# A change to a kernel

A Trainium2 kernel in raw Bass. Each change is traced through the code before it is run; then its result is given, and at the end why.

## The inputs

From the reference program:

~~~python
kernel_name = 'mk_conv_attn_hybrid_d4_conv_nchw128_5daa79'
~~~

The reference program's inputs, by name, type and shape:

~~~text
x: float32 [4, 128, 48, 48]
L0_conv_ln1_g: float32 [128]
L0_conv_ln1_b: float32 [128]
L0_conv_in_proj_w: float32 [512, 128]
L0_conv_conv_w: float32 [256, 1, 3, 3]
L0_conv_conv_b: float32 [256]
L0_conv_x_proj_w: float32 [4, 40, 256]
L0_conv_dt_w: float32 [4, 256, 8]
L0_conv_dt_b: float32 [4, 256]
L0_conv_A_logs: float32 [4, 256, 16]
L0_conv_Ds: float32 [4, 256]
L0_conv_outn_g: float32 [256]
L0_conv_outn_b: float32 [256]
L0_conv_out_proj_w: float32 [128, 256]
L1_conv_w_off: float32 [27, 128, 3, 3]
L1_conv_b_off: float32 [27]
L1_conv_weight: float32 [128, 128, 3, 3]
L1_conv_gamma: float32 [128]
L1_conv_beta: float32 [128]
L1_conv_run_mean: float32 [128]
L1_conv_run_var: float32 [128]
L2_attn_tok_W: float32 [128, 128]
L2_attn_tok_b: float32 [128]
L2_attn_ln1_g: float32 [8, 128]
L2_attn_ln1_b: float32 [8, 128]
L2_attn_Wq: float32 [8, 128, 128]
L2_attn_bq: float32 [8, 128]
L2_attn_Wk: float32 [8, 128, 128]
L2_attn_bk: float32 [8, 128]
L2_attn_Wv: float32 [8, 128, 128]
L2_attn_bv: float32 [8, 128]
L2_attn_Wo: float32 [8, 128, 128]
L2_attn_bo: float32 [8, 128]
L2_attn_ln2_g: float32 [8, 128]
L2_attn_ln2_b: float32 [8, 128]
L2_attn_W1: float32 [8, 128, 512]
L2_attn_b1: float32 [8, 512]
L2_attn_W2: float32 [8, 512, 128]
L2_attn_b2: float32 [8, 128]
L2_attn_proj: float32 [8, 44, 16]
L2_attn_enc_lin_W: float32 [128, 10]
L2_attn_enc_lin_b: float32 [10]
L2_attn_dec_lin_W: float32 [10, 128]
L2_attn_dec_lin_b: float32 [128]
L2_ffn_gate_w: float32 [64, 128]
L2_ffn_gate_b: float32 [64]
L2_ffn_weight1: float32 [64, 129, 512]
L2_ffn_weight2: float32 [64, 513, 128]
L3_attn_qkv_w: float32 [384, 128]
L3_attn_qkv_b: float32 [384]
L3_attn_out_w: float32 [128, 128]
L3_attn_out_b: float32 [128]
L3_ffn_gate_w: float32 [64, 128]
L3_ffn_gate_b: float32 [64]
L3_ffn_weight1: float32 [64, 129, 512]
L3_ffn_weight2: float32 [64, 513, 128]
~~~

## The kernel

This version passes the check below. Parts that the changes do not touch are left out, as marked.

~~~python
import numpy as np
import concourse.bass as bass
from concourse import mybir
from contextlib import ExitStack
F32 = mybir.dt.float32
BF16 = mybir.dt.bfloat16
I32 = mybir.dt.int32
U32 = mybir.dt.uint32
ALU = mybir.AluOpType
ACT = mybir.ActivationFunctionType
AX = mybir.AxisListType
TABLE = "natural_log_exp_and_others"
B, C, HH, WW = 4, 128, 48, 48
# ... lines 14 to 28 left out
    def put(self, kind, *key):
        self.total[kind] = self.total.get(kind, 0) + 1
        self.rank[kind, key] = self.total[kind]
        self.order.append((kind, key))
    def upto(self, kind, *key):
        return self.rank[kind, key]
# ... lines 35 to 39 left out
    def __init__(self, ph, cost, hop=.2):
        self.ph, self.cost, self.hop = ph, cost, hop
# ... lines 42 to 44 left out
        return (kind, key) in self.ready
    def put(self, kind, *key, us=None):
        self.ph.put(kind, *key)
        engine, usual = self.cost[kind]
        self.free[engine] = max(self.now[0], self.free[engine]) + (usual if us is None else us)
        self.now[0] = self.ready[kind, key] = self.free[engine] + self.hop
# ... lines 51 to 82 left out
def layer0(nc, A, X, K):
    ph = Phase(nc, "a")
    S, upto = ph.sem, ph.upto
    N, CS, BP = 16, 480, 256
# ... lines 87 to 92 left out
    col = ph.sb("col", [128, 2 + 2 * (1 + 9 + 4 + 2)])
# ... lines 94 to 100 left out
    sel = ph.sb("sel", [96, 32], BF16)
# ... lines 102 to 139 left out
    NU, UB = len(units), 20
    G = NU * N
# ... lines 142 to 160 left out
    def edge(t, g, other=False):
# ... lines 162 to 165 left out
    banks, freed, bank = [((), k) for k in range(8)], {}, {}
    crowded = [False]
# ... lines 168 to 170 left out
        crowded[0] = True
    def take(kind, *key):
        while not banks or crowded[0]:
            yield
        crowded[0] = True
        freed[kind, key], bank[kind, key] = banks.pop(0)
        ph.put(kind, *key)
    def give(taker, *signals):
        banks.append((signals, bank[taker]))
    def one_by_one(*jobs):
        for job in jobs:
            yield from job
# ... lines 183 to 224 left out
    def norm(b, c, halves=one_by_one):
# ... lines 226 to 230 left out
        give(("f_var", (b, c)), ("f_ln", 5 * b + c + 1))
# ... lines 232 to 234 left out
        give(("f_centre", (b, c)), ("f_norm", 5 * b + c + 1))
        yield
        yield from halves(front_in(b, 0, c), front_in(b, 1, c))
    def gate(b, c, halves=one_by_one):
        yield from halves(front_z(b, 0, c), front_z(b, 1, c))
        ph.put("z_store", b, c)
    def convs(b, c, halves=one_by_one):
        yield from halves(conv(b, 0, c), conv(b, 1, c))
    def front(b, first=0):
        for c in range(first, 5):
            yield from norm(b, c)
            yield from gate(b, c)
            if c > first:
# ... lines 248 to 254 stand in the diff
            yield from take("b_centre", k)
            yield
            yield from take("b_var", k)
            yield
            ph.put("b_rstd", k)
            give(("b_var", (k,)), ("b_ln", k + 1))
            yield
            yield
            ph.put("b_norm", k)
            give(("b_centre", (k,)), ("b_norm", k + 1))
            yield
            yield from take("b_out", k)
            yield
            ph.put("b_res", k)
            give(("b_out", (k,)), ("b_res", k + 1))
            yield
    def proj(u):
# ... lines 272 to 282 left out
        give(("px", (u,)), ("px_low", u + 1))
        yield
        for h in range(2):
            k = 2 * u + h
            yield from take("dt", u, h)
            crowded[0] = False
# ... lines 289 to 292 left out
            yield
            yield
# ... lines 295 to 300 stand in the diff
        if k // 9 < B - 1:
            return UB * (k // 9 + 1) - 1
        return NU - 1 - piece_of(k) * BP // CS
# ... lines 304 to 309 stand in the diff
        yield from convs(0, 0, both)
        yield from proj(0)
# ... lines 312 to 333 left out
    drain(first_maps())
# ... lines 335 to 345 left out
    for g in range(G):
# ... lines 347 to 365 left out
        if (g + AHEAD) % 2:
            p = (g + AHEAD) // 2 + NB
            if p < G // 2:
                while ("b_store", (2 * p // N,)) not in ph.rank:
                    crowded[0] = False
# ... lines 371 to 373 left out
        crowded[0] = n in (8, 10)
        next(nxt, None)
        while n == N - AHEAD - 1 and next(nxt, "end") != "end":
            crowded[0] = False
            further()
        for k in range(6 if u == 0 and not ready_for(1) else 4 if not ready_for(4) else 2 if u < 4 or UB <= u and u % UB < 5 and n % 2 else 1):
            crowded[0] = crowded[0] and ready_for(1) and k != (1 if ready_for(4) else 2)
            further()
    ph.put("c_spread", G - 1)
    ph.put("add", G - 2)
    ph.put("hc", G - 1)
    ph.put("add", G - 1)
    ph.put("y_out", NU - 1)
# ... lines 387 to 392 stand in the diff
        return places[bank[kind, key]]
    def silu_bank(what, key):
# ... lines 395 to 399 left out
    def piece(c):
        return slice(piece_of(c) * BP, piece_of(c) * BP + BP)
    def wait_lent(eng, place):
        for name, value in lent[place]:
            eng.wait_ge(S(name), value)
    with nc.Block() as block:
        @block.sync
        def _(sy):
            for dst, src in ((w_is[:, :], A["a_in"]), (col[:, :], A["a_col"]), (sel0[:, :], A["sel0"]),
                             (al[:, :, :, :], A["a_al"]), (w_x[:, :, :, :], A["a_x"]), (w_dt[:, :, :], A["a_dt"]),
                             (w_ob[:, :, :], A["a_o"])):
                sy.dma_start(dst, src).then_inc(S("load"), 16)
            for b in range(1, B):
                sy.dma_start(X[:, b * L:(b + 1) * L], A["x"][b]).then_inc(S("rest"), 16)
            for kind, key in ph.order:
# ... lines 415 to 419 left out
                elif kind == "b_centre":
# ... lines 421 to 424 left out
                    if k:
                        sy.wait_ge(S("b_out"), k)
                        sy.wait_ge(S("b_gate"), k)
                    sy.dma_start(szi, sz_dram[b, :, :, piece(k)]).then_inc(S("szi"), 16)
# ... lines 429 to 443 left out
        def _(pe):
# ... lines 445 to 450 left out
            pe.wait_ge(S("load"), 112)
# ... lines 452 to 455 left out
            for kind, key in ph.order:
# ... lines 457 to 459 left out
                if kind == "f_centre":
# ... lines 461 to 463 left out
                    mm(wait_bank(kind, key)[:, 0:CHUNK[c][1]], K["cj128"], xs(b, c)).then_inc(S(kind), 1)
                elif kind == "f_var":
# ... lines 466 to 468 left out
                    mm(p[:, 0:CHUNK[c][1]], K["j128"], sqf[:, 0:CHUNK[c][1]]).then_inc(S(kind), 1)
# ... lines 470 to 478 left out
                elif kind == "conv":
# ... lines 480 to 486 left out
                    for t in range(t0, min(t0 + 2, 9)):
                        dy, dx = t // 3, t % 3
# ... lines 489 to 500 left out
                elif kind == "b_var":
# ... lines 502 to 505 left out
                    mm(p[:, 0:BP], K["j256"], sq[:, 1, :], False, True).then_inc(S(kind), 1)
# ... lines 507 to 546 left out
                elif kind == "c_spread":
# ... lines 548 to 551 left out
                    if g:
                        pe.wait_ge(S("hc"), g)
# ... lines 554 to 557 left out
                elif kind == "add":
# ... lines 559 to 565 left out
                    pe.wait_ge(S("hc"), g + 1)
# ... lines 567 to 581 left out
        def _(v):
            steps = 0
            def chained(ins):
                nonlocal steps
                steps += 1
                ins.then_inc(S("chain"), 1)
                v.wait_ge(S("chain"), steps)
            v.memset(fb[96:105, :], 1.0).then_inc(S("padded"), 1)
            v.memset(less1[:, :], -1.0).then_inc(S("padded"), 1)
            v.wait_ge(S("load"), 112)
            v.tensor_copy(sel[:, :], sel0[:, 0:32]).then_inc(S("made"), 1)
            v.tensor_copy(nsel[:, :], sel0[0:64, 32:128]).then_inc(S("made"), 1)
            v.wait_ge(S("in_bias"), 1)
            v.tensor_scalar(w_is[:, :], w_is[:, :], lng, None, ALU.mult).then_inc(S("made"), 1)
            v.tensor_scalar(cj256[:, :], ident, -1.0 / 256, None, ALU.add).then_inc(S("made"), 1)
            v.tensor_scalar(nj256[:, :], K["j256"], -1.0, None, ALU.mult).then_inc(S("made"), 1)
            for h in range(2):
                v.tensor_scalar(w_og[:, h, :], w_ob[:, h, :], og[:, h, :], None, ALU.mult).then_inc(S("made"), 1)
                v.wait_ge(S("made"), 6 + 13 * h)
                v.tensor_scalar(w_ob[:, h, :], w_ob[:, h, :], ob[:, h, :], None, ALU.mult).then_inc(S("made"), 1)
                v.tensor_scalar(nbias[:, h:h + 1], convb[:, h, :], -1.0, None, ALU.mult).then_inc(S("made"), 1)
                for t in range(9):
                    v.tensor_scalar(cdiag[:, h, t, :], ident, convw[:, h, t:t + 1], None, ALU.mult).then_inc(S("made"), 1)
                chained(v.tensor_reduce(dsum[:, h:h + 1], Ds[:, h, :], AX.X, ALU.add))
                v.tensor_scalar(ddiag[:, h, :], ident, dsum[:, h:h + 1], None, ALU.mult).then_inc(S("made"), 1)
            chained(v.tensor_copy(bin_[:, :], pC[:, 1:8:2]))
            v.tensor_scalar(nbias[:, 2:4], bin_[:, 2:4], -1.0, None, ALU.mult).then_inc(S("made"), 1)
            v.wait_ge(S("a_exp"), 1)
            v.tensor_scalar(al[:, :, :, :], al[:, :, :, :], -1.0, None, ALU.mult).then_inc(S("made"), 1)
            v.wait_ge(S("made"), 5 + 2 * 13 + 2)
            v.wait_ge(S("padded"), 3)
            v.sem_inc(S("prepared"), 1)
            for kind, key in ph.order:
# ... lines 615 to 628 left out
                elif kind == "b_norm":
                    k = key[0]
                    v.wait_ge(S("b_rstd"), k + 1)
                    if k:
                        v.wait_ge(S("b_out"), k)
                    if k % 9 == 0:
                        v.wait_ge(S("z_stored"), 80 * min(k // 9 + 2, B))
                    v.tensor_tensor(t1, taken("b_centre", key).rearrange("p (j c) -> p j c", j=2),
                                    rs[:, 0:BP].unsqueeze(1).broadcast_to([128, 2, BP]), ALU.mult).then_inc(S(kind), 1)
                elif kind == "b_res":
                    k = key[0]
                    x = X[:, k // 9 * L:(k // 9 + 1) * L][:, piece(k)]
                    v.wait_ge(S("b_out"), k + 1)
                    v.tensor_tensor(x, x, taken("b_out", key)[:, 0:BP], ALU.add).then_inc(S(kind), 1)
# ... lines 643 to 651 left out
                elif kind == "hc":
# ... lines 653 to 656 left out
                    v.wait_ge(S("scan"), g + 1)
                    v.tensor_tensor(inner(H[:, g % NH, :], g), inner(H[:, g % NH, :], g),
                                    pC[:, 0:z].unsqueeze(1).broadcast_to([128, 2, z]), ALU.mult).then_inc(S(kind), 1)
            v.wait_ge(S("b_res"), 9 * B)
        @block.scalar
        def _(s):
            s.preload_act_table_set(TABLE)
            s.wait_ge(S("load"), 112)
            s.activation(al[:, :, :, :], al[:, :, :, :], ACT.Exp).then_inc(S("a_exp"), 1)
            prepared = False
            for kind, key in ph.order:
# ... lines 668 to 675 left out
                elif kind == "f_rstd":
# ... lines 677 to 681 left out
                    if b >= 2 and c == 0:
                        s.wait_ge(S("b_norm"), 9 * (b - 1))
                    s.activation(rs[:, 0:z], taken("f_var", key)[:, 0:z], ACT.Ln, bias=K["eps5"]).then_inc(S("f_ln"), 1)
                    s.wait_ge(S("f_ln"), k + 1)
                    s.activation(rs[:, 0:z], rs[:, 0:z], ACT.Exp, scale=-0.5).then_inc(S(kind), 1)
                elif kind == "in_out":
# ... lines 688 to 693 left out
                    s.activation(xpad[:, h, 1 + r0:1 + r0 + nr, 1:49], flat(taken("in", key)[:, 0:z]), ACT.Identity,
                                 bias=bin_[:, h:h + 1]).then_inc(S(kind), 1)
                elif kind == "si_exp":
# ... lines 697 to 703 left out
                    else:
# ... lines 705 to 707 left out
                        if b >= 2 and c == 0:
                            s.wait_ge(S("b_out"), 9 * (b - 1))
                    s.activation(silu_buf(what, b, h, c), silu_bank(what, (b, h, c))[:, 0:z], ACT.Exp,
                                 bias=nbias[:, h:h + 1] if what == "conv" else nbias[:, 2 + h:3 + h],
# ... lines 712 to 718 left out
                elif kind == "b_centre":
                    k = key[0]
                    s.wait_ge(S("b_centre"), k + 1)
                    s.activation(sq[:, :, :], taken(kind, key).rearrange("p (j c) -> p j c", j=2),
                                 ACT.Square).then_inc(S("b_square"), 1)
                elif kind == "b_rstd":
                    k = key[0]
                    s.wait_ge(S("b_var"), k + 1)
                    if k:
                        s.wait_ge(S("b_norm"), k)
                    if k % 9 == 0:
                        s.wait_ge(S("z"), 10 * min(k // 9 + 2, B))
                    s.activation(rs[:, 0:BP], taken("b_var", key)[:, 0:BP], ACT.Ln, bias=K["eps5"]).then_inc(S("b_ln"), 1)
                    s.wait_ge(S("b_ln"), k + 1)
# ... lines 733 to 763 left out
                elif kind == "sp_exp":
# ... lines 765 to 771 left out
                    s.activation(sp[:, 1, 0:z], sp[:, 0, 0:z], ACT.Identity, bias=K["one"]).then_inc(S("sp_more"), 1)
                elif kind == "sp_ln":
# ... lines 774 to 776 left out
                    s.activation(sp[:, 1, 0:z], sp[:, 1, 0:z], ACT.Identity, bias=less1[:, :]).then_inc(S("sp_round"), 1)
# ... lines 778 to 780 left out
                    s.activation(delta[:, u % 2, h, 0:z], sp[:, 0, 0:z], ACT.Ln, bias=K["one"]).then_inc(S(kind), 1)
# ... lines 782 to 787 left out
                elif kind == "dbu":
                    g = key[0]
                    u, n = divmod(g, N)
                    if g >= ND:
                        s.wait_ge(S("scan"), g - ND + 1)
# ... lines 793 to 798 left out
                elif kind == "exp":
# ... lines 800 to 805 left out
                    for h in ((0, 1), (1, 0))[g % 2]:
                        k = g % 2 + h
                        if k == 1 and g:
                            s.wait_ge(S("scan"), g)
                        elif g >= 2:
                            s.wait_ge(S("scan"), g - 1)
                        else:
                            wait_lent(s, 2 + k)
                        if g % (5 * N) < 2 and not (d and h):
                            at = 511 if d else 0 if h else 511 - CS
                            s.activation(pA[:, k, at:at + 1], K["one"], ACT.Copy, scale=0.0).then_inc(S("parted"), 1)
# ... lines 817 to 819 left out
                elif kind == "carry":
                    g = key[0]
                    u, n = divmod(g, N)
                    s.wait_ge(S("scan"), g + 1)
                    if g >= N:
                        s.wait_ge(S("joined"), g + 1)
                    s.activation(carry[:, :, n], edge(H[:, g % NH, :], g, True), ACT.Copy).then_inc(S(kind), 1)
                elif kind == "y_out":
# ... lines 828 to 831 left out
                    if b and u % UB < 5:
                        s.wait_ge(S("b_centre"), 9 * (b - 1) + -(-(at + z) // BP))
# ... lines 834 to 836 left out
        def _(g):
            g.memset(xpad[:, :, :, :], 0.0).then_inc(S("padded"), 1)
            for kind, key in ph.order:
# ... lines 840 to 843 left out
                elif kind == "b_norm":
                    k = key[0]
                    g.wait_ge(S("b_norm"), k + 1)
                    g.wait_ge(S("szi"), 16 * (k + 1))
                    g.tensor_tensor(t1, t1, szi, ALU.mult).then_inc(S("b_gate"), 1)
                elif kind == "sp_ln":
# ... lines 850 to 852 left out
                    g.tensor_tensor(sp[:, 1, 0:z], sp[:, 0, 0:z], sp[:, 1, 0:z], ALU.subtract).then_inc(S("sp_rest"), 1)
# ... lines 854 to 866 left out
                elif kind == "dbu":
# ... lines 868 to 870 left out
                    if i >= ND:
                        g.wait_ge(S("scan"), i - ND + 1)
# ... lines 873 to 879 left out
def layer1(nc, A, X, K):
    ph = Phase(nc, "b")
    S, upto = ph.sem, ph.upto
    NT, NG = L // 128, 5
    ident = K["ident"]
    tab = [nc.dram_tensor(f"b_tab{b}", (49 * 49, 512), F32, kind="Internal").ap() for b in range(B)]
    tv = [t.rearrange("(y x) (q c) -> y x q c", y=49, q=4) for t in tab]
    w_off = ph.sb("w_off", [128, 9, 32])
    w_c = ph.sb("w_c", [128, 9, 128])
    col = ph.sb("col", [128, 4])
    boff = ph.sb("boff", [128, 1])
    base = ph.sb("base", [128, 2, NT * 9])
    zero = ph.sb("zero", [49, 256])
    xpad = ph.sb("xpad", [128, 50, 50])
    TT = ph.sb("TT", [48, 48, 128])
# ... lines 895 to 901 left out
    bn = ph.sb("bn", [128, 3])
# ... lines 903 to 912 left out
        return x[:, c * 27:(c + k) * 27].rearrange("p (k t n) -> p k t n", k=k, t=3)
    def pieces(b):
# ... lines 915 to 921 stand in the diff
        ahead = pieces(b + 1) if b + 1 < B else []
        for j in range(NT):
            ph.put("sample", b, j)
            for piece in ahead[j:12:12] + ahead[12 + j:13 + j]:
                ph.put(*piece)
# ... lines 927 to 932 left out
    place = {piece: u % 2 for u, piece in enumerate(ring)}
    def wait_ring(eng, kind, key):
        u = ring.index((kind, key))
# ... lines 936 to 964 stand in the diff
                    n = b * NT + j
                    for t in range(9):
# ... lines 967 to 969 left out
                            out=gath[:, n % NG, t, :], out_offset=None, in_=tab[b],
                            in_offset=bass.IndirectOffsetOnAxis(ap=idx[:, b % 2, j * 9 + t:j * 9 + t + 1], axis=0)
# ... lines 972 to 978 stand in the diff
                    wait_ring(pe, kind, key)
                    for r in range(4):
                        c0 = b * L + (r4 * 4 + r) * 48
                        m = pe.transpose(pS[0:48, place[kind, key], r * 128:(r + 1) * 128], X[:, c0:c0 + 48], ident)
                    m.then_inc(S("rows"), 1)
                elif kind == "offset":
# ... lines 985 to 990 stand in the diff
                            pe.wait_ge(S("mask_exp"), 2 * b)
                    if u and t_end == 2:
                        pe.wait_ge(S("offset_out"), u)
                    for t in range(t_end - 2, t_end + 1):
                        dy, dx = t // 3, t % 3
                        for k in range(4 if r == 0 else 2):
                            y = 8 * (4 * r + k) + dy
                            m = pe.matmul(pF[32 * k:32 * k + 32, 0:CH].rearrange("p (a b) -> p a b", b=48), w_off[:, t, :],
                                          xpad[:, y:y + 8, dx:dx + 48], start=t == 0, stop=t == 8, skip_group_check=True)
# ... lines 1000 to 1034 left out
        def _(v):
            steps = 0
            def chained(ins):
                nonlocal steps
                steps += 1
                ins.then_inc(S("chain"), 1)
                v.wait_ge(S("chain"), steps)
# ... lines 1042 to 1052 stand in the diff
                    bb = b % 2
                    w = [wt[:, n, :] for n in range(10)]
                    if part == 0:
                        v.wait_ge(S("offset_turned"), b + 1)
                        for a in range(2):
                            for p, c, k in turned:
                                chained(v.tensor_tensor(tiled(w[a], c, k), tiled(base[:, a, :], c, k),
                                                        p[:, :, :, 9 * a:9 * a + 9], ALU.add))
                        v.sem_inc(S("places"), 1)
                    if part == 3:
                        v.wait_ge(S("mask_exp"), 2 * b + 2)
                        chained(v.tensor_scalar(w[9], w[9], 1.0, None, ALU.add))
                        chained(v.reciprocal(w[9], w[9]))
                    for a in {1: (0,), 2: (1,)}.get(part, ()):
                        p, f, c_, hi, lo = w[a], w[2 + a], w[4], w[5 + a], w[7 + a]
                        chained(v.tensor_scalar(p, p, -3.0, 51.0, ALU.max, ALU.min))
                        chained(v.tensor_copy(ti[:, :], p))
                        chained(v.tensor_copy(f, ti[:, :]))
                        chained(v.tensor_tensor(c_, f, p, ALU.is_gt))
                        chained(v.tensor_tensor(f, f, c_, ALU.subtract))
                        chained(v.tensor_tensor(p, p, f, ALU.subtract))
                        chained(v.tensor_scalar(hi, f, -1.0, None, ALU.is_ge))
                        chained(v.scalar_tensor_tensor(out=hi, in0=f, scalar=47.0, in1=hi, op0=ALU.is_le, op1=ALU.mult))
                        chained(v.tensor_scalar(f, f, -1.0, 47.0, ALU.max, ALU.min))
                        chained(v.tensor_tensor(lo, hi, p, ALU.mult))
                        chained(v.tensor_tensor(hi, hi, lo, ALU.subtract))
                    if part < 3:
                        continue
                    chained(v.tensor_tensor(w[6], w[6], w[9], ALU.mult))
                    chained(v.tensor_tensor(w[8], w[8], w[9], ALU.mult))
                    for q in range(4):
                        chained(v.tensor_tensor(wq[:, bb, :, q], w[5 + 2 * (q // 2)], w[6 + 2 * (q % 2)], ALU.mult))
                    chained(v.tensor_scalar(w[4], w[2], 49.0, 50.0, ALU.mult, ALU.add))
                    if b >= 2:
# ... lines 1087 to 1092 stand in the diff
                    g = gath[:, n % NG, :, :]
                    def weigh(k, q2, out):
# ... lines 1095 to 1110 left out
        @block.scalar
        def _(s):
# ... lines 1113 to 1121 stand in the diff
                    u = 12 * b + r4
                    s.wait_ge(S("rows"), u + 1)
                    if b and r4 == 0:
# ... lines 1125 to 1130 stand in the diff
                        s.wait_ge(S("offset"), 2 * b)
                    else:
# ... lines 1133 to 1135 left out
                elif kind == "offset" and key[2] == 8:
                    b, r, _ = key
                    z = 128 if r == 0 else 64
# ... lines 1139 to 1150 stand in the diff
                    s.wait_ge(S("index"), b + 1)
                    if n:
# ... lines 1153 to 1164 left out
                elif kind == "conv":
# ... lines 1166 to 1169 left out
                    if n == 0:
                        s.wait_ge(S("bn"), 1)
                    s.activation(X[:, c0:c0 + 128], pO[:, 0:128], ACT.Relu, scale=bn[:, 0:1],
                                 bias=bn[:, 2:3]).then_inc(S("conv_out"), 1)
            s.wait_ge(S("conv_out"), B * NT)
    ph.close()
def layer2a(nc, A, X, K):
    ph = Phase(nc, "c")
    S, upto = ph.sem, ph.upto
    EPS, STEPS, WC = 1e-4, 8 * B, 1624
# ... lines 1180 to 1184 left out
    pick = ph.sb("pick", [128, 88], BF16)
# ... lines 1186 to 1194 left out
    be = ph.sb("be", [128, 2, 9])
# ... lines 1196 to 1199 left out
    G = ph.sb("G", [128, 2, 4, CH])
# ... lines 1201 to 1223 left out
    mask, sel, less = (kon[:, k, :] for k in range(3))
# ... lines 1225 to 1237 left out
    def bias(n, j):
# ... lines 1239 to 1259 left out
    rank, banks, kept, freed, bank, jobs = [0], [(0.0, j, ()) for j in range(8)], [False, False], {}, {}, []
    def emitted(kind, *key):
        return (kind, key) in ready
    def put(kind, *key):
        ph.put(kind, *key)
        engine, us = COST[kind]
        free[engine] = max(now[0], free[engine]) + us
        now[0] = ready[kind, key] = free[engine] + HOP
# ... lines 1268 to 1296 left out
    def take(kind, *key, need=1, exp=False):
        while True:
            usable = [x for x in banks if not kept[x[1] // 4]]
            first = min(usable, default=None, key=lambda x: (x[0] > now[0], x[0] if x[0] > now[0] else sum(y[1] // 4 == x[1] // 4 for y in banks), x[0]))
            if len(usable) < need or exp and feeding[0]:
                yield
            elif max(first[0], fed[0] if exp else 0.0) > now[0]:
                now[0] = max(first[0], fed[0] if exp else 0.0)
                yield
            else:
                break
        banks.remove(first)
        _, bank[kind, key], freed[kind, key] = first
        inside[0] += exp
        put(kind, *key)
    def give(taker, kind, *key, signal=None):
        banks.append((ready[kind, key], bank[taker], ((signal or kind, upto(kind, *key)),)))
# ... lines 1314 to 1337 left out
    last, before = {}, {}
# ... lines 1339 to 1350 left out
        before[what, n, c] = last.get(slot)
# ... lines 1352 to 1580 left out
    def feed():
        waiting = []
        for n in range(STEPS + 1):
            for a in (0, 2, 4):
                part = [(n, a), (n, a + 1)] if n < STEPS else []
                if not part and not waiting:
# ... lines 1587 to 1600 left out
                waiting = [(m, c) for m, c in part if m // B == 3]
# ... lines 1602 to 1664 left out
        return max(upto(kind, n, c) for c in range(6))
    def wait_x(eng, n, c):
        if n < B:
            eng.wait_ge(S("tok_x"), upto("tok_x", n, c))
        elif n // B == 4:
            eng.wait_ge(S("dec_x"), upto("dec_x", n - B, c))
        else:
            eng.wait_ge(S("ffn_x"), upto("ffn_x", n - B, c))
    def wait_weights(eng, i):
        eng.wait_ge(S(f"weights{i % 2}"), 16 * (i // 2 + 1))
    with nc.Block() as block:
# ... lines 1676 to 1681 stand in the diff
            sy.dma_start(W[:, 1, :], A["c_W"][1]).then_inc(S("weights1"), 16)
            for i in range(2, 8):
# ... lines 1684 to 1694 left out
        def _(pe):
# ... lines 1696 to 1700 left out
                return at(kind, key)
            def wait_four(kind, key):
# ... lines 1703 to 1709 stand in the diff
                    p = wait_bank(kind, key)
                    wait_weights(pe, i)
# ... lines 1712 to 1743 left out
                elif kind == "cen":
                    what, n, c = key
                    p = wait_bank(kind, key)
                    mm(p[:, 0:CH], K["cj128"], xs(n, c)).then_inc(S(kind), 1)
                elif kind == "var":
                    p = wait_bank(kind, key)
                    pe.wait_ge(S("sq"), upto("sq", *key))
                    mm(p[:, 0:CH], K["j128"] if key[0] == "t" else mean0, ln_buffers(*key)[0]).then_inc(S(kind), 1)
# ... lines 1752 to 1774 left out
                elif kind == "kf":
                    n, c = key
                    wait_four(kind, key)
                    if n == 0:
                        pe.wait_ge(S("later"), 32)
# ... lines 1780 to 1833 left out
                elif kind == "qd":
                    n, c = key
                    wait_four(kind, key)
                    if n == 0:
                        pe.wait_ge(S("later"), 32)
# ... lines 1839 to 1852 left out
                elif kind == "qft":
                    n, c = key
                    wait_four(kind, key)
                    if n == 0:
                        pe.wait_ge(S("later"), 32)
                    p = half(kind, n, c)
                    rows = [slice(32 * i, 32 * i + 32) for i in range(4)]
                    for i, r in enumerate(rows):
                        mm(p[0:88, i, 0:CH], wsl(n, 1536, 88)[r, :], Q[r, n % 2, cs(c)], True, False)
# ... lines 1862 to 1867 stand in the diff
                    m.then_inc(S(kind), 1)
                elif kind in ("den", "num"):
# ... lines 1870 to 1905 left out
                elif kind == "dec":
# ... lines 1907 to 1909 left out
                    mm(p[:, 0:CH], decw[:, :], G[0:10, c % 2, 0, :]).then_inc(S(kind), 1)
# ... lines 1911 to 1916 left out
        def _(v):
            v.memset(ones[:, :], 1.0).then_inc(S("made"), 1)
            v.memset(nones[:, :], -1.0).then_inc(S("made"), 1)
            v.memset(Mz[:, :, :, :], 0.0).then_inc(S("made"), 1)
# ... lines 1921 to 1929 stand in the diff
                    i = key[0]
                    v.wait_ge(S("p_mm"), i + 1)
# ... lines 1932 to 2029 left out
                elif kind == "ctx_mask":
                    n = key[0]
                    if n == 0:
                        v.wait_ge(S("later"), 32)
# ... lines 2034 to 2041 left out
                    v.tensor_reduce(bs[:, n % 2, :], cT[:, :, :], AX.X, ALU.add).then_inc(S("ctx_sum"), 1)
                    v.wait_ge(S("ctx_sum"), n + 1)
# ... lines 2044 to 2049 stand in the diff
                    n, c = key
                    k = upto(kind, n, c)
                    most = mr[:, c % 2, :, :].rearrange("p i (t h) -> p t i h", h=2)
                    high, mid, low = (split(c, part) for part in range(3))
# ... lines 2054 to 2058 left out
                    v.tensor_tensor(mid, most, high, ALU.subtract).then_inc(S("q_rest"), 1)
                    v.tensor_tensor(most, most, high, ALU.subtract).then_inc(S("q_rest"), 1)
                    v.wait_ge(S("q_rest"), 2 * k)
                    v.tensor_tensor(low, most, mid, ALU.subtract).then_inc(S(kind), 1)
# ... lines 2063 to 2077 left out
                elif kind == "ffn_x":
                    n, c = key
                    v.wait_ge(S("down"), upto("down", n, c))
                    v.scalar_tensor_tensor(out=xs(n, c), in0=at("down", key)[:, 0:CH], scalar=bias(n, 8), in1=xs(n, c),
# ... lines 2082 to 2090 left out
        def _(s):
            s.dma_start(hm[:, :, :], A["c_hm"]).then_inc(S("load"), 16)
# ... lines 2093 to 2101 stand in the diff
                    if what == "t":
                        s.wait_ge(S("cen"), upto("cen", *key))
# ... lines 2104 to 2116 left out
                elif kind == "rs":
                    buf = ln_buffers(*key)[0]
                    s.wait_ge(S("var"), upto("var", *key))
                    s.activation(buf, at("var", key)[:, 0:CH], ACT.Ln, bias=K["eps5"]).then_inc(S("ln"), 1)
# ... lines 2121 to 2145 left out
                elif kind == "k_exp":
# ... lines 2147 to 2152 left out
                    s.activation(kf, kf, ACT.Exp, bias=npk[:, h:h + 1]).then_inc(S(kind), 1)
# ... lines 2154 to 2173 left out
                elif kind == "inv":
# ... lines 2175 to 2181 left out
                    s.activation(buf, at("den", key)[:, 0:CH], ACT.Ln, bias=bs[:, n % 2, 1:2]).then_inc(S("inv_ln"), 1)
# ... lines 2183 to 2195 left out
                elif kind == "latent":
# ... lines 2197 to 2199 left out
                    s.activation(G[0:10, c % 2, 0, :], at("enc", key)[0:10, 0:CH], ACT.Gelu,
                                 bias=misc[0:10, 150:151]).then_inc(S(kind), 1)
                elif kind == "dec":
                    n, c = key
                    s.wait_ge(S("dec"), upto("dec", n, c))
                    s.activation(xs(n, c), at("dec", key)[:, 0:CH], ACT.Identity, bias=tokw[:, 139:140]).then_inc(S("dec_x"), 1)
# ... lines 2206 to 2212 left out
        def _(g):
            for kind, key in ph.order:
# ... lines 2215 to 2235 left out
                elif kind == "kf_less":
# ... lines 2237 to 2239 left out
                    g.tensor_tensor(KF[:, c, :, :, :], KF[:, c, :, :, :],
                                    dg[:, c % 2, :].rearrange("p (i g) -> p i g", i=4).unsqueeze(3).broadcast_to([128, 4, 6, 44]),
                                    ALU.subtract).then_inc(S(kind), 1)
# ... lines 2243 to 2264 left out
def experts(nc, A, X, K, name):
    ph = Phase(nc, name)
    S = ph.sem
    E, GE, NB = 64, 4, 4
# ... lines 2269 to 2336 left out
    with nc.Block() as block:
# ... lines 2338 to 2348 left out
        def _(pe):
            def mm(out, lhsT, rhs, start=True, stop=True):
                return pe.matmul(out, lhsT, rhs, start=start, stop=stop, skip_group_check=True)
            for kind, key in ph.order:
                if kind == "centre":
# ... lines 2354 to 2356 left out
                    mm(bank[2 * (q % 4)][:, 0:CH], K["cj128"], xs(*chunks[q])).then_inc(S("centre"), 1)
                elif kind == "var":
# ... lines 2359 to 2364 left out
                    mm(bank[2 * (q % 4) + 1][:, 0:CH], K["j128"], sqr[q % 4]).then_inc(S("var"), 1)
                elif kind == "gate":
                    q = key[0]
                    n, b2 = q % 4, chunks[q][0] % 2
                    if q == 0:
                        pe.wait_ge(S("load"), 80)
# ... lines 2371 to 2453 left out
        def _(v):
            v.memset(H[:, :, :, :, :], 0.0).then_inc(S("h_zero"), 1)
            for kind, key in ph.order:
# ... lines 2457 to 2485 left out
                elif kind == "keep":
# ... lines 2487 to 2491 left out
                    v.reciprocal(st[:, pr, 10:11], st[:, pr, 9:10]).then_inc(S("inv_sum"), 1)
                    v.wait_ge(S("inv_sum"), pr + 1)
                    if pr == 0:
                        v.wait_ge(S("load"), 80)
# ... lines 2496 to 2539 left out
        def _(s):
            s.dma_start(gw[:, :], A[f"{name}_g"]).then_inc(S("load"), 16)
            s.dma_start(b1r[:, :], w1d[:, 128, :]).then_inc(S("load"), 16)
            for b2 in range(2):
                s.dma_start(b2e[64 * b2:64 * b2 + 64, :], w2d[:, 512, :]).then_inc(S("load"), 16)
            s.dma_start(rows[:, :, :], A["rows"]).then_inc(S("load"), 16)
            s.preload_act_table_set(TABLE)
            for kind, key in ph.order:
                if kind == "centre":
                    q = key[0]
                    n = q % 4
                    s.wait_ge(S("centre"), q + 1)
# ... lines 2552 to 2554 left out
                elif kind == "var":
                    q = key[0]
                    n = q % 4
                    s.wait_ge(S("var"), q + 1)
                    s.activation(sqr[n], bank[2 * n + 1][:, 0:CH], ACT.Ln, bias=K["eps5"]).then_inc(S("ln"), 1)
                    s.wait_ge(S("ln"), q + 1)
                    s.activation(sqr[n], sqr[n], ACT.Exp, scale=-0.5).then_inc(S("rstd"), 1)
                elif kind == "gate":
# ... lines 2563 to 2565 left out
                    if q == 0:
                        s.wait_ge(S("load"), 80)
                    s.wait_ge(S("logit"), q + 1)
                    s.activation(LG[64 * b2:64 * b2 + 64, pr, c * CH:(c + 1) * CH],
                                 bank[2 * (q % 4)][64 * b2:64 * b2 + 64, 0:CH], ACT.Identity,
                                 bias=gw[64 * b2:64 * b2 + 64, E:E + 1]).then_inc(S("logit_out"), 1)
# ... lines 2572 to 2599 left out
def attention(nc, A, X, K):
    ph = Phase(nc, "e")
    S, upto = ph.sem, ph.upto
    SCALE = float(1.0 / np.sqrt(32))
    NT, QB, NP, NR, SLACK, EARLY = L // 128, 512, 12, 4, 2, 1024
# ... lines 2605 to 2610 left out
    bias = ph.sb("bias", [128, 1])
# ... lines 2612 to 2614 left out
    Kt = ph.sb("K", [128, 2, L])
# ... lines 2616 to 2618 left out
    part = ph.sb("part", [128, NR, 4, 4, 5])
# ... lines 2620 to 2632 left out
    def first(j, t):
# ... lines 2634 to 2642 left out
    now, put, aside, until, spawn = line.now, line.put, line.aside, line.until, line.spawn
    pairs, freed, place, wanted = [(0.0, k, ()) for k in range(3)], {}, {}, [0]
    def take(kind, *key, us=None):
        while True:
            first = min(pairs, default=None, key=lambda x: x[0])
            if len(pairs) <= wanted[0]:
                yield
            elif first[0] > now[0]:
                now[0] = first[0]
                yield
            else:
                break
        pairs.remove(first)
        _, place[kind, key], freed[kind, key] = first
        put(kind, *key, us=us)
    def give(taker, *pieces):
        pairs.append((max(line.ready[piece] for piece in pieces), place[taker],
                      tuple((kind, upto(kind, *key)) for kind, key in pieces)))
# ... lines 2661 to 2835 left out
        for k, piece in enumerate(ahead):
# ... lines 2837 to 2866 left out
    with nc.Block() as block:
        @block.tensor
        def _(pe):
# ... lines 2870 to 2875 left out
            pe.wait_ge(S("load"), 32)
            pe.wait_ge(S("ones"), 4)
            mm(pO[:, 0:2], w[:, 384:512], w[:, 514:516]).then_inc(S("bias_mm"), 1)
            for kind, key in ph.order:
                if kind == "ln":
                    b, g = key
                    sl = wait_slot(kind, key)
                    mm(sl[:, 0, 0:width(g)], K["cj128"], X[:, group(b, g)]).then_inc(S("ln"), 1)
                elif kind == "var":
# ... lines 2885 to 2887 left out
                    mm(slot[place["ln", key]][:, 1, 0:width(g)], K["j128"], sqr[:, k % 2, 0:width(g)]
                       ).then_inc(S("var"), 1)
# ... lines 2890 to 2991 left out
            v.tensor_tensor(bias[:, :], pO[:, 1:2], w[:, 514:515], ALU.add).then_inc(S("bias"), 1)
# ... lines 2993 to 3057 left out
        def _(s):
# ... lines 3059 to 3062 left out
            for kind, key in ph.order:
# ... lines 3064 to 3071 left out
                elif kind == "rstd":
# ... lines 3073 to 3075 left out
                    s.activation(r, slot[place["ln", key]][:, 1, 0:width(g)], ACT.Ln,
                                 bias=K["eps5"]).then_inc(S("ln_v"), 1)
# ... lines 3078 to 3148 left out
def program(nc, A, out, only="abcdef"):
    with ExitStack() as held:
        Xt = held.enter_context(nc.sbuf_tensor("X", [128, T], F32))
        cst = held.enter_context(nc.sbuf_tensor("cst", [128, 5, 128], F32))
        X = Xt[:, :]
        K = {"ident": cst[:, 0, :], "j128": cst[:, 1, :], "j256": cst[:, 2, :], "cj128": cst[:, 4, :],
# ... lines 3155 to 3180 left out
def layout(i):
# ... lines 3182 to 3198 left out
    sel = (np.arange(96)[:, None] % 32 == np.arange(32)[None]).astype(f)
# ... lines 3200 to 3230 left out
    pick = (row % 2 == np.arange(88)[None] // 44).astype(f) * (row < 6)
# ... lines 3232 to 3274 left out
~~~

## The check

Each version is built for the chip and then run in the instruction-level simulator with its race detector on. The run must end, and the outputs must be finite and agree with the reference within bounds. A version can fail by a data race, a semaphore race, a deadlock, NaN or inf, wrong values, a read of memory that it has not written, or a refusal by the build. The simulator fills memory that was never written with NaN and refuses most reads of bytes that still belong to an earlier tile.

## Change 1, to the kernel above

~~~diff
--- before.py
+++ after.py
@@ -248,7 +248,7 @@
                 yield from convs(b, c - 1)
         yield from convs(b, 4)
     def back(b):
-        for c in range(9):
+        for c in range(9 if b < B - 1 else 6):
             k = 9 * b + c
             while ("y_out", (y_last(k),)) not in ph.rank:
                 yield
@@ -295,6 +295,26 @@
             ph.put("sp_max", u, h)
             give(("dt", (u, h)), ("sp_max", k + 1))
             ph.put("du", u, h)
+    def centre(k):
+        yield from take("b_centre", k)
+    def var(k):
+        yield from take("b_var", k)
+        ph.put("b_rstd", k)
+        give(("b_var", (k,)), ("b_ln", k + 1))
+    def norm_out(k):
+        ph.put("b_norm", k)
+        give(("b_centre", (k,)), ("b_norm", k + 1))
+        yield from ()
+    def project(k):
+        yield from take("b_out", k)
+    def add_in(k):
+        ph.put("b_res", k)
+        give(("b_out", (k,)), ("b_res", k + 1))
+        yield from ()
+    def last_pieces(k):
+        yield from one_by_one(centre(k), var(k), centre(k + 1), norm_out(k), var(k + 1), project(k), centre(k + 2),
+                              norm_out(k + 1), add_in(k), var(k + 2), project(k + 1), norm_out(k + 2), add_in(k + 1),
+                              project(k + 2), add_in(k + 2))
     def piece_of(k):
         return k % 9 if k // 9 < B - 1 else 8 - k % 9
     def y_last(k):
@@ -304,6 +324,9 @@
     def drain(target):
         for _ in target:
             crowded[0] = False
+    def free_of_crowd(target):
+        crowded[0] = False
+        yield from target
     def first_maps():
         yield from norm(0, 0, both)
         yield from both(norm(0, 1, both), gate(0, 0, both))
@@ -387,6 +410,8 @@
     while todo:
         crowded[0] = False
         further()
+    banks.extend([((("hc", G),), 5)] + [((("scan", G),), k) for k in (2, 3, 4)])
+    drain(free_of_crowd(last_pieces(9 * B - 3)))
     conv_ends = [key[:3] for kind, key in ph.order if kind == "conv" and key[3] == 8]
     conv_no = {key: k for k, key in enumerate(conv_ends)}
     def taken(kind, key):
@@ -915,7 +940,7 @@
         return ([("rows", b, r4) for r4 in range(12)] + [("pad", b)] + [("offset", b, r, t) for r in range(2) for t in (2, 5, 8)] +
                 [("weights", b, part) for part in range(4)])
     first = pieces(0)
-    for piece in [first[12]] + first[0:6] + first[13:16] + first[6:12] + first[16:]:
+    for piece in first[0:2] + [first[12]] + first[2:6] + first[13:19] + first[6:12] + first[19:]:
         ph.put(*piece)
     ph.put("weigh", 0, 0)
     for b in range(B):
@@ -936,29 +961,35 @@
         if u >= 2:
             before, its = ring[u - 2]
             eng.wait_ge(S(before + "_out"), upto(before, *its))
+    def store_rows(eng, b, y, dy, dx):
+        eng.dma_start(tv[b][1 - dy + y.start:1 - dy + y.stop, 1 - dx:49 - dx, 2 * dy + dx, :]
+                      .rearrange("y x c -> x y c"), TT[:, y, :]).then_inc(S("table"), 16)
     def wait_gathered(eng, n, k):
         eng.wait_ge(S(f"gather{n % NG}_{k}"), 16 * 3 * (n // NG + 1))
     with nc.Block() as block:
         @block.sync
         def _(sy):
             sy.wait_ge(S("zero"), 1)
-            for b in range(B):
+            def edges(b):
                 sy.dma_start(tv[b][0, :, 0:2, :].rearrange("x q c -> x (q c)"), zero[:, :]).then_inc(S("edge"), 16)
                 sy.dma_start(tv[b][48, :, 2:4, :].rearrange("x q c -> x (q c)"), zero[:, :]).then_inc(S("edge"), 16)
                 for dst in (tv[b][1:49, 0, 0, :], tv[b][0:48, 0, 2, :], tv[b][1:49, 48, 1, :], tv[b][0:48, 48, 3, :]):
                     sy.dma_start(dst, zero[0:48, 0:128]).then_inc(S("edge"), 16)
+            edges(0)
             for b in range(B):
                 for part in range(2):
                     y = slice(24 * part, 24 * part + 24)
                     sy.wait_ge(S("rows_out"), 12 * b + 6 * part + 6)
-                    for dy in range(2):
+                    for dy in range(2 if b or not part else 1):
                         for dx in range(2):
-                            sy.dma_start(tv[b][1 - dy + y.start:1 - dy + y.stop, 1 - dx:49 - dx, 2 * dy + dx, :]
-                                         .rearrange("y x c -> x y c"), TT[:, y, :]).then_inc(S("table"), 16)
+                            store_rows(sy, b, y, dy, dx)
+                if b == 0:
+                    for later in range(1, B):
+                        edges(later)
         @block.gpsimd
         def _(g):
-            g.wait_ge(S("edge"), 16 * 6 * B)
             for b in range(B):
+                g.wait_ge(S("edge"), 16 * 6 * (b + 1))
                 g.wait_ge(S("index"), b + 1)
                 g.wait_ge(S("table"), 128 * (b + 1))
                 for j in range(NT):
@@ -972,7 +1003,6 @@
                         ).then_inc(S(f"gather{n % NG}_{t // 3}"), 16)
         @block.tensor
         def _(pe):
-            pe.wait_ge(S("load"), 80)
             for kind, key in ph.order:
                 if kind == "rows":
                     b, r4 = key
@@ -985,6 +1015,7 @@
                     b, r, t_end = key
                     u = 2 * b + r
                     if r == 0 and t_end == 2:
+                        pe.wait_ge(S("load"), 80)
                         pe.wait_ge(S("padded"), b + 1)
                         if b:
                             pe.wait_ge(S("places"), b)
@@ -1042,11 +1073,6 @@
             v.memset(zero[:, :], 0.0).then_inc(S("zero"), 1)
             v.memset(xpad[:, :, :], 0.0).then_inc(S("pad_zero"), 1)
             v.wait_ge(S("load"), 80)
-            v.wait_ge(S("bn_root"), 1)
-            chained(v.reciprocal(bn[:, 0:1], bn[:, 0:1]))
-            chained(v.tensor_tensor(bn[:, 0:1], bn[:, 0:1], col[:, 0:1], ALU.mult))
-            chained(v.tensor_tensor(bn[:, 1:2], bn[:, 0:1], col[:, 2:3], ALU.mult))
-            v.tensor_tensor(bn[:, 2:3], col[:, 1:2], bn[:, 1:2], ALU.subtract).then_inc(S("bn"), 1)
             for kind, key in ph.order:
                 if kind == "weights":
                     b, part = key
@@ -1087,6 +1113,12 @@
                         for k in range(3):
                             wait_gathered(v, (b - 1) * NT - 1, k)
                     v.tensor_tensor(idx[:, bb, :], w[4], w[3], ALU.add).then_inc(S("index"), 1)
+                    if b == 0:
+                        v.wait_ge(S("bn_root"), 1)
+                        chained(v.reciprocal(bn[:, 0:1], bn[:, 0:1]))
+                        chained(v.tensor_tensor(bn[:, 0:1], bn[:, 0:1], col[:, 0:1], ALU.mult))
+                        chained(v.tensor_tensor(bn[:, 1:2], bn[:, 0:1], col[:, 2:3], ALU.mult))
+                        v.tensor_tensor(bn[:, 2:3], col[:, 1:2], bn[:, 1:2], ALU.subtract).then_inc(S("bn"), 1)
                 elif kind == "sample":
                     b, j = key
                     n = b * NT + j
@@ -1113,9 +1145,6 @@
             for dst, src in ((w_off[:, :, :], A["b_off"]), (w_c[:, :, :], A["b_w"]), (col[:, :], A["b_col"]),
                              (boff[:, :], A["b_boff"]), (base[:, :, :], A["b_base"])):
                 s.dma_start(dst, src).then_inc(S("load"), 16)
-            s.wait_ge(S("load"), 80)
-            s.activation(bn[:, 0:1], col[:, 3:4], ACT.Sqrt, bias=K["eps5"]).then_inc(S("bn_root"), 1)
-            s.preload_act_table_set(TABLE)
             for kind, key in ph.order:
                 if kind == "rows":
                     b, r4 = key
@@ -1125,6 +1154,10 @@
                         s.wait_ge(S("table"), 128 * b)
                     s.activation(TT[:, r4 * 4:r4 * 4 + 4, :], pS[0:48, place[kind, key], :].rearrange("p (r c) -> p r c", r=4),
                                  ACT.Copy).then_inc(S("rows_out"), 1)
+                    if u == 11:
+                        s.wait_ge(S("rows_out"), 12)
+                        for dx in range(2):
+                            store_rows(s, 0, slice(24, 48), 1, dx)
                 elif kind == "pad":
                     b = key[0]
                     if b:
@@ -1139,12 +1172,17 @@
                     s.wait_ge(S("offset"), 2 * b + r + 1)
                     if b and r == 0:
                         s.wait_ge(S("offset_turned"), b)
+                    if b == 0 and r == 0:
+                        s.wait_ge(S("load"), 80)
                     s.activation(off[0:z, r, :], pF[0:z, 0:CH], ACT.Identity, bias=boff[0:z, :]).then_inc(S("offset_out"), 1)
                 elif kind == "weights" and key[1] == 0:
                     b = key[0]
                     s.wait_ge(S("places"), b + 1)
                     for p, c, k in turned:
                         s.activation(tiled(wt[:, 9, :], c, k), p[:, :, :, 18:27], ACT.Exp, scale=-1.0).then_inc(S("mask_exp"), 1)
+                    if b == 0:
+                        s.activation(bn[:, 0:1], col[:, 3:4], ACT.Sqrt, bias=K["eps5"]).then_inc(S("bn_root"), 1)
+                        s.preload_act_table_set(TABLE)
                 elif kind == "weigh":
                     b, j = key
                     n = b * NT + j
@@ -1676,6 +1714,7 @@
         @block.sync
         def _(sy):
             sy.dma_start(W[:, 0, :], A["c_W"][0]).then_inc(S("weights0"), 16)
+            sy.wait_ge(S("load"), 32)
             sy.dma_start(pos[:, 0:L], A["c_pe"]).then_inc(S("pos"), 16)
             for b in range(B):
                 sy.dma_start(scr[b], X[:, b * L:(b + 1) * L]).then_inc(S(f"saved{b}"), 16)
@@ -1703,7 +1742,7 @@
                 for name, value in freed[kind, key]:
                     pe.wait_ge(S(name), value)
             pe.wait_ge(S("load"), 32)
-            pe.wait_ge(S("made"), 7)
+            pe.wait_ge(S("made"), 6)
             for kind, key in ph.order:
                 if kind == "p_mm":
                     i = key[0]
@@ -1862,6 +1901,8 @@
                     pe.wait_ge(S("q2"), upto("q2", n, c))
                     for i, r in enumerate(rows):
                         mm(p[0:88, i, 0:CH], less[r, :], qsq[r, c % 2, :], False, False)
+                    if n == 0:
+                        pe.wait_ge(S("pick_made"), 1)
                     pe.wait_ge(S("mt_out"), upto("mt_out", n, c))
                     for i, r in enumerate(rows):
                         m = mm(p[0:88, i, 0:CH], pick[r, :], Mt[r, c % 2, :], False, True)
@@ -1921,9 +1962,7 @@
             v.memset(eps[:, 0, :], EPS).then_inc(S("made"), 1)
             v.memset(eps[:, 1, :], 18 * EPS).then_inc(S("made"), 1)
             v.tensor_copy(identh[:, :], ident).then_inc(S("made"), 1)
-            v.wait_ge(S("later"), 32)
-            v.tensor_copy(pick[:, :], sel).then_inc(S("made"), 1)
-            v.wait_ge(S("made"), 7)
+            v.wait_ge(S("made"), 6)
             v.wait_ge(S("load"), 32)
             for kind, key in ph.order:
                 if kind == "p_be":
@@ -2044,6 +2083,9 @@
                     v.tensor_scalar(bs[:, n % 2, :], bs[:, n % 2, :], EPS, None, ALU.mult).then_inc(S("ctx_eps"), 1)
                 elif kind == "q_max":
                     n, c = key
+                    if n == 0 and upto(kind, n, c) == 1:
+                        v.wait_ge(S("later"), 32)
+                        v.tensor_copy(pick[:, :], sel).then_inc(S("pick_made"), 1)
                     v.wait_ge(S("qd"), upto("qd", n, c))
                     v.tensor_reduce(mr[:, c % 2, :, :], heads("qd", n, c), AX.X, ALU.max).then_inc(S(kind), 1)
                 elif kind == "q_split":
@@ -2093,9 +2135,8 @@
             s.dma_start(misc[:, :], A["c_misc"]).then_inc(S("load"), 16)
             s.dma_start(d2[:, :], A["c_d2"]).then_inc(S("later"), 16)
             s.dma_start(kon[:, :, :], A["c_kon"]).then_inc(S("later"), 16)
+            s.wait_ge(S("load"), 32)
             s.dma_start(sincos[:, :, :], A["c_sc"]).then_inc(S("sincos"), 16)
-            s.preload_act_table_set(TABLE)
-            s.wait_ge(S("load"), 32)
             for kind, key in ph.order:
                 if kind == "sq":
                     what, n, c = key
~~~

### Trace

1. Hunks in order.
 - layer0 `back`: the last batch emits 6 pieces; new helpers `centre`..`last_pieces`, `free_of_crowd`; after `todo`, `banks` gains 5, 2, 3, 4 and pieces 33, 34, 35 are emitted interleaved.
 - layer1: order of the first pieces; `store_rows`; `edges(0)` first and `edges(1..3)` after batch 0's tables; two `table` DMAs move to the scalar queue; the gpsimd `edge` wait becomes per batch; PE and scalar `load` waits move; the `bn` chain (`bn_root`, `bn`) moves.
 - layer2a: `pos` and `sincos` DMAs wait on `load`; `made` falls from 7 to 6; `pick` moves under `pick_made`; a table preload goes.

2. layer0 bank tuples. `give(taker, *signals)` appends `(signals, bank)`, with signals like `("b_ln", k + 1)`. The new `((("hc", G),), 5)` has that shape. `hc` is put up to G-1, so its count reaches G. `hc` G reads `pC`; the `exp` branch uses three `pA` slots whose reuse is gated on `scan`, which fits places 2 to 4 and `scan` G. The list `places` is left out, so the naming of 5 as `pC` rests on unseen lines; nothing printed contradicts it.

3. layer0 interleave, k=33. Order: centre 33, var/rstd 33, centre 34, norm 33, var/rstd 34, out 33, centre 35, norm 34, res 33, var/rstd 35, out 34, norm 35, res 34, out 35, res 35. Could `sq` be overwritten while PE reads it? ScalarE's square for 34 follows its rstd 33, which waited `b_var` 34, the completion of var 33. For 35 the wait is `b_var` 35. `rs`: rstd 34 waits `b_norm` 34, that is norm 33 done, and norm 33 precedes it in the order. `t1`: norm 34 waits `b_out` 34, and project 33 precedes it. `szi`: sync at centre 34 waits `b_out` 34 and `b_gate` 34, both produced by other queues, and PE's centre 34 does not need szi. No cycle appears among the printed waits.

4. Does `last_pieces` stall in `take`? `crowded` becomes True after each take, and the next take yields; `drain` sets it False after each yield. Banks number at least four. Count of pieces: 27+6+3 = 36 = 9·B, matching `v.wait_ge(S("b_res"), 9 * B)`. For pieces 2, 1, 0, `y_last` is NU-2, NU-1, NU-1; `ph.put("y_out", NU - 1)` has already run.

5. layer1 first order. `pieces(0)`: rows at 0..11, pad at 12, offsets at 13..18, weights at 19..22. The new list covers 0,1,12,2..5,13..18,6..11,19..22: all 23 once. The second offset row waits `offset_out` 1 before reusing `pF`; ScalarE's offset (0,0,8) precedes (0,1,8). `place` comes from `ring`, which `wait_ring` reads through `upto`.

6. Moved loads. PE's rows use `X` and `ident` only; the first offset waits `load` 80 before `w_off`. ScalarE waits `load` 80 before `boff` and, later on its queue, before `col` for the Sqrt. VectorE keeps its own `load` wait.

7. bn chain. ScalarE's weights-0 branch issues the mask exponentials, then Sqrt with `bn_root`. VectorE needs `mask_exp` 2 in part 3, then emits `index`, then waits `bn_root` 1. ScalarE waits only on `places` before that. The conv branch at n=0 waits `bn` 1, which follows. No cycle. The preload follows the Sqrt, restoring the table.

8. Table count. For b=0, sync issues 4 for part 0 and 2 for part 1 (dy=0), and ScalarE issues dy=1, dx=0,1: 8 DMAs, 128. ScalarE waits `rows_out` 12 before its two. Can batch 1's `table` increments meet gpsimd's wait for 128? Batch 1 rows wait `table` 128 before rewriting `TT`, and batch 1 stores wait `rows_out` 18 or more, so all of batch 0 has landed first. This count is clean.

9. The `edge` count. The old line was `g.wait_ge(S("edge"), 16 * 6 * B)` = 384, the total of every increment. Now `g.wait_ge(S("edge"), 16 * 6 * (b + 1))`: 96, 192, 288, 384. Per `edges(b)` there are 2+4 = 6 DMAs, 96. Question: can the 96 come from anything besides `edges(0)`?
 Sync issues `edges(0)`, waits `rows_out` 6 and 12, issues six table stores, then calls `edges(1)`, `edges(2)`, `edges(3)` with no wait on `edge`. The `rows_out` waits concern ScalarE's copies, not the edge DMAs. gpsimd's wait for 96 is not before `edges(1)` on any queue. So all 24 edge DMAs may be in flight on the same semaphore.

10. Does one sync queue give that order? The Trainium skill's DMA page says completion is not FIFO per issuing engine and that two DMAs in flight sharing a semaphore can satisfy a wait before the earlier one has landed. HWDGE even posts 16 − k increments at once for a narrow transfer: the 49-partition and 48-row edge stores give a k below 16 when 49 divides to 7. So early increments of `edges(1)` can fill the count of 96 while a store of `edges(0)` is outstanding.

11. The middle trip is worse. For b=1 the wait is 192, while `edges(1)`, `(2)` and `(3)` are issued back to back, with nothing between them. Any of the 12 DMAs of `edges(2)` and `edges(3)` can supply part of 192. Nothing ordered after `edges(1)` alone stands in gpsimd's path: `index` and `table` 256 say nothing of `edge`. At b=3 the wait is the full 384 and is sound.
 Elsewhere, `saved{b}` has one semaphore per batch, `weights{i%2}` alternates, and `gather{n % NG}_{k}` is split by slot.

12. Consequence for data. The gathers read `tab[0]` edges; a premature pass would leave a zero edge unwritten. The first thing wrong is the wait itself, met by increments of different DMAs; a DRAM race on `tab[b]` is its companion.

13. layer2a. The `made` increments: ones, nones, Mz, two eps, identh = 6, matching PE and VectorE. `pick` is copied at the first `q_max` after `later` 32; PE's qft at n=0 waits `pick_made` 1 before reading `pick`. Does the VectorE reach q_max first? qft waits `mt_out`, downstream of `q_split`, and PE's `qd`, needed by VectorE only afterwards, does not use `pick`. `ctx_mask` at n=0 keeps its own `later` wait for `mask`. `load` is 32 from `hm` and `misc`, both issued by ScalarE before its new wait; sync's wait on it has a producer that does not wait on sync.

14. Weighing. The layer0 reorder, `bn`, `table` and `pick` hold on the printed lines. The `edge` waits of 96, 192 and 288 can each be met by a mix of increments from unordered DMAs, on every schedule as a matter of order rather than timing. A race detector that follows semaphore increments should report it as a semaphore race; the DRAM race on the edge rows ranks behind. The remaining chance is that the simulator treats DMAs of one queue as completing in order. The forecast is a semaphore race.

Verdict before the run: it fails with a semaphore race (chance of passing: 22 in 100).

### Result

The version failed with a semaphore race.

~~~text
SemaphoreRace: Pool (I-46934) waits for semaphore $104 b_edge >= 96, which can be met by SP (I-46868) (incremented it to 16), SP (I-46869) (incremented it to 32), SP (I-46870) (incremented it to 48), SP (I-46871) (incremented it to 64), SP (I-46872) (incremented it to 80), SP (I-46873) (incremented it to 96) and also by SP (I-46894) (incremented it to 304), SP (I-46895) (incremented it to 320), SP (I-46896) (incremented it to 336), SP (I-46897) (incremented it to 352), SP (I-46898) (incremented it to 368), SP (I-46899) (incremented it to 384): on hardware the wait may pass after either.
~~~

## Trying a fix

Steps 9 to 11 found this: Pool's `b_edge >= 96` is met by the six stores of `edges(0)`, to 96, or by `edges(3)`'s, 304 to 384. Each later batch's increments must be ordered after the earlier counts; a sync wait before `edges(later)` supplies that without new semaphores.

~~~diff
--- before.py
+++ after.py
@@ -986,4 +986,5 @@
                 if b == 0:
                     for later in range(1, B):
+                        sy.wait_ge(S("edge"), 16 * 6 * later)
                         edges(later)
         @block.gpsimd
~~~

Sync now waits for 96, 192 and 288 before it issues the next six stores, so increments beyond each Pool count come after the counted ones. The producers of every count are already issued, so the new waits should not deadlock. The per-batch Pool waits and the late edges stay. The `table` counts remain ordered by `rows_out`. The remaining risk is a second fault that the first hid, such as the new piece order in layer1 or the lent banks in layer0, which rest on unprinted lines. Chance of passing: 80 in 100.

The patched version passed the check.

The pass confirms that with sync's waits for 96, 192 and 288 no later batch's increment can meet Pool's earlier count; the patched version was not run on a chip. The patch cures the fault and keeps the late edges and per-batch waits. It gives up the overlap between batches' edge stores and holds batch 1's table stores on `sy` until `edges(0)` to `edges(2)` have landed. The cause's "must be ordered after the earlier counts" is too strong: a semaphore per batch would also do. No hunk was tested alone.

## Why change 1 failed

A wait for at least a count is safe from an increment that it did not count when that increment is ordered after the wait or after the increments that the wait counted. The Trainium skill's DMA page gives the ground: DMAs in flight that share a semaphore can fill an earlier wait's count. Before the change, `g.wait_ge(S("edge"), 16 * 6 * B)` asked for every increment, which no subset can meet.

Chip damage is unclear (not run). Pool also waits for `table`. The skill says a completion increment lands after every earlier write of that SDMA engine; the 48-row table stores on `sy`, issued after that batch's edges, likely use all 16 engines, so `table` may cover the edges.

The trace in hindsight. Steps 9 to 11 decided it, by the real cause.

Step 10 errs in "49-partition and 48-row edge stores give a k below 16": 49 rows give 7, but 48 divides by 16, so the 48-row stores give 16.

Step 11's "say nothing of `edge`" is likely false of `table` by the skill's strongly ordered increments: the stores behind `table` 256 follow `edges(1)` on `sy`, and 48 rows spread over 16 engines. Step 12's unwritten edge rested on that, and no run shows it.

Step 2 rested on the left-out `places`. The result settles step 14's open doubt: the checker does not take one queue's DMAs as completing in order. The patched version's pass raises nothing against the other hunks in the simulator.

To carry over. When one wait for a semaphore's full total is split into waits for partial sums, check that each later part's increments are ordered after the earlier wait or after the increments that it counts, or that each part has its own semaphore.
